# A change to a kernel

A Trainium2 kernel in raw Bass. Each change is traced through the code before it is run; then its result is given, and at the end why.

## The inputs

From the reference program:

~~~python
kernel_name = 'mk_prb_d1_jaxref_r4_e87aea'
_drawn_inputs = setup_inputs
def setup_inputs(seed: int=0):
    np.random.seed(seed)
    _w = jnp.asarray
    def _L0_attn_setup():
        import jax, jax.numpy as jnp
        import numpy as np
        B, S, D = (2, 512, 256)
        H = 16
        DK = 256
        DV = 256
        EPS = 1e-05
        key = jax.random.key(seed)
        k1, k2, k3, k4 = jax.random.split(key, 4)
        x = jax.random.normal(k1, (B, S, D), dtype=jnp.float32)
        Wq = jax.random.normal(k2, (DK, D), dtype=jnp.float32) * 0.02
        Wk = jax.random.normal(k3, (DK, D), dtype=jnp.float32) * 0.02
        Wv = jax.random.normal(k4, (DV, D), dtype=jnp.float32) * 0.02
        return {'x': x, 'Wq': Wq, 'Wk': Wk, 'Wv': Wv}
    _L0_attn_in = _L0_attn_setup()
    def _L0_ffn_setup():
        import jax, jax.numpy as jnp
        import numpy as np
        D_MODEL = 256
        HIDDEN = 1024
        NUM_EXPERTS = 8
        TOP_K = 2
        key = jax.random.key(seed)
        k_x, k_g, k_in, k_out = jax.random.split(key, 4)
        bound_in = 1.0 / HIDDEN
        bound_out = 1.0 / D_MODEL
        x = jax.random.normal(k_x, (2, 512, D_MODEL), dtype=jnp.float32)
        w_gate = jax.random.uniform(k_g, (NUM_EXPERTS, D_MODEL), dtype=jnp.float32, minval=-D_MODEL ** (-0.5), maxval=D_MODEL ** (-0.5))
        w_in = jax.random.uniform(k_in, (NUM_EXPERTS, HIDDEN, D_MODEL), dtype=jnp.float32, minval=-bound_in, maxval=bound_in)
        w_out = jax.random.uniform(k_out, (NUM_EXPERTS, D_MODEL, HIDDEN), dtype=jnp.float32, minval=-bound_out, maxval=bound_out)
        return {'x': x, 'w_gate': w_gate, 'w_in': w_in, 'w_out': w_out}
    _L0_ffn_in = _L0_ffn_setup()
    _d = {'L0_attn_x': _L0_attn_in['x'], 'L0_attn_Wq': _L0_attn_in['Wq'], 'L0_attn_Wk': _L0_attn_in['Wk'], 'L0_attn_Wv': _L0_attn_in['Wv'], 'L0_ffn_w_gate': _L0_ffn_in['w_gate'], 'L0_ffn_w_in': _L0_ffn_in['w_in'], 'L0_ffn_w_out': _L0_ffn_in['w_out']}
    _x0 = _d['L0_attn_x']
    _d['L0_attn_x'] = jax.random.normal(jax.random.fold_in(jax.random.key(seed), 1), (4, 1024, 256), dtype=_x0.dtype)
    del _x0
    return _d
def setup_inputs(seed=0):
    import zlib
    import numpy as np
    out = dict(_drawn_inputs(seed))
    spreads = {}
    factors = {'L0_attn_Wq': 8.0,
     'L0_attn_Wk': 8.0,
     'L0_attn_Wv': 8.0,
     'L0_ffn_w_gate': 22.411,
     'L0_ffn_w_in': 8.0,
     'L0_ffn_w_out': 8.0}
    for name, (base, spread) in spreads.items():
        noise = np.random.default_rng([zlib.crc32(name.encode()), seed]).standard_normal(out[name].shape)
        drawn = base * np.exp(spread * noise) if base else spread * noise
        out[name] = jnp.asarray(drawn.astype(out[name].dtype))
    for name, factor in factors.items():
        out[name] = (out[name] * factor).astype(out[name].dtype)
    return out
~~~

## The kernel

This version passes the check below. Parts that the changes do not touch are left out, as marked.

~~~python
import concourse.bass as bass
from concourse import mybir
from contextlib import ExitStack
FP32 = mybir.dt.float32
FP32R = mybir.dt.float32r
BF16 = mybir.dt.bfloat16
ALU = mybir.AluOpType
ACT = mybir.ActivationFunctionType
AX = mybir.AxisListType
P = 128
EPS = 1e-5
BIG = 3e38
def attention_and_experts(nc, x, wq_t, wk_t, wv_t, wg_t, w_in, w_out_t, out):
    BATCH, S, D = x.shape
    T = BATCH * S
    NT = T // P
    KT = D // P
    HEADS = 16
    DH = D // HEADS
    NB = HEADS * BATCH
    TB = T // NB
    G = D // DH
    POS = TB * G
    NKT = POS // P
# ... lines 25 to 28 left out
    BC = CH // TB
    E, HID, _ = w_in.shape
    HU = HID // 2 // P
    VW = DH + 1
    TERMS = 3
    FR = DH * TERMS
    SR = FR + 2
    ROWS = P // 2
    SLOTS = 4
    TPB = NT // BATCH
    EARLY = BATCH - 1
# ... lines 40 to 45 stand in the diff
    out_v = out.rearrange("a (t p) d -> p (a t) d", p=P)
    qk_d = nc.dram_tensor("qk_d", [G, 2, 2, DH, T], FP32, kind="Internal").ap()
    feat_d = nc.dram_tensor("feat_d", [NB, 2, 2, DH, POS], FP32, kind="Internal").ap()
    v_d = nc.dram_tensor("v_d", [T, 2, NKT * VW], FP32, kind="Internal").ap()
    ctx = ExitStack()
    with ctx:
        def sb(name, shape, dt=FP32):
            return ctx.enter_context(nc.sbuf_tensor(name, shape, dt))
        def sem(name, n=None):
            if n is None:
                return ctx.enter_context(nc.semaphore(name))
            return [ctx.enter_context(nc.semaphore(f"{name}{i}")) for i in range(n)]
        acc = sb("acc", [P, NT, D])
        xn = sb("xn", [P, NT, D])
        mth = sb("mth", [P, KT, E, D], FP32R)
        mtl = sb("mtl", [P, KT, E, D], FP32R)
        wqkh = sb("wqkh", [P, 2, KT, D], FP32R)
        wqkl = sb("wqkl", [P, 2, KT, D], FP32R)
        wvgh = sb("wvgh", [P, KT, D + E], FP32R)
        wvgl = sb("wvgl", [P, KT, D + E], FP32R)
        ident = sb("ident", [P, P])
        onesm = sb("onesm", [P, P])
        xth = sb("xth", [P, SETS, KT, CH], FP32R)
        xtl = sb("xtl", [P, SETS, KT, CH], FP32R)
        stage = sb("stage", [P, 2, 2 * KT, CH])
        wqk = stage[:, 1, 0:2].rearrange("p k t -> p (k t)").rearrange("p (f k d) -> p f k d", f=2, k=KT)
        wvg = stage[:, 1, 2:4].rearrange("p k t -> p (k t)")[:, 0:KT * (D + E)].rearrange("p (k o) -> p k o", k=KT)
        vstage = sb("vstage", [P, TC, 2, NKT, VW])
        st = sb("st", [P, TC, 6])
        part = sb("part", [P, 4, TC])
        mean = sb("mean", [P, TC])
        var = sb("var", [P, TC])
        veps = sb("veps", [P, TC])
        rstd = sb("rstd", [P, TC])
        mhalf = sb("mhalf", [P, 8])
        epst = sb("epst", [P, 8])
        zero = sb("zero", [P, 8])
        lg = sb("lg", [P, NT, E])
        rank = sb("rank", [P, E])
        picks = sb("picks", [P, 4, NT, E])
        eq, oh1, oh2, lm = (picks[:, i] for i in range(4))
        gates = sb("gates", [P, NT, E])
        top1 = sb("top1", [P, NT])
        top2 = sb("top2", [P, NT])
        first = sb("first", [P, NT])
        gap = sb("gap", [P, NT])
        ex = sb("ex", [P, NT])
        gs = sb("gs", [P, NT])
        g1 = sb("g1", [P, NT])
        g2 = sb("g2", [P, NT])
        wp = sb("wp", [P, 4, POS])
        scaled_by = wp[:, 0:2, :].rearrange("p s (e d) -> p s e d", d=D)
        vsum = wp[:, 2, 0:2 * D].rearrange("p (s d) -> p s d", s=2)
        late_scaled = stage[:, 0].rearrange("p k t -> p (k t)").rearrange("p (s e d) -> p s e d", s=2, d=D)
        late_vsum = stage[:, 1, 0].rearrange("p (s d) -> p s d", s=2)
        outs = [stage[:, i // 2, 2 * (i % 2):2 * (i % 2) + 2].rearrange("p k (t d) -> p (k t) d", d=D) for i in range(4)]
        qf = sb("qf", [P, SLOTS, POS], FP32R)
        kf = sb("kf", [P, SLOTS, HALF], FP32R)
        room = [wp[:, i, :] for i in range(4)]
        room += [tokens[:, TC * c:TC * (c + 1), :].rearrange("p t d -> p (t d)") for tokens in (xn, acc) for c in range(NC // 2, NC)]
        win = [r.rearrange("p (h d) -> p h d", h=HU) for r in room[0::2]]
        wout = [r.rearrange("p (h d) -> p h d", h=HU) for r in room[1::2]]
        WS = len(win)
        vb = sb("vb", [P, 2, NKT, VW])
        weights = [picks[:].rearrange("p i t e -> p (i t e)"), vstage[:].rearrange("p t o k v -> p (t o k v)")[:, 0:POS]]
# ... lines 111 to 119 stand in the diff
        bmean = sb("bmean", [P, BATCH, 2])
        bvar = sb("bvar", [P, BATCH])
        brstd = sb("brstd", [P, BATCH])
        bshift = sb("bshift", [P, BATCH])
        ps = ctx.enter_context(nc.psum_tensor("ps", [P, 8, 512], FP32))
# ... lines 125 to 127 left out
        MAX_BANK = (0, 2)
        ST_BANK = (4, 5, 7)
        Y_BANK = (4, 5, 7, 6)
        PV_BANK = 6
        MEAN_BANK = (1, 3)
        w_small = sem("w_small")
        x_in = sem("x_in", NC)
        const_step = sem("const_step")
# ... lines 136 to 163 left out
        y_ready = sem("y_ready", E // 2)
        ff_added = sem("ff_added", BY_VECTOR)
        ff_scaled = sem("ff_scaled", E // 2 - BY_VECTOR)
        ff_step = sem("ff_step")
        ff_sum = sem("ff_sum")
        att_const = sem("att_const")
        feat_in = sem("feat_in", SLOTS)
# ... lines 171 to 174 left out
        pv_evac = sem("pv_evac")
        turn_ready = sem("turn_ready")
        turn_done = sem("turn_done")
        msplit = sem("msplit")
# ... lines 179 to 184 stand in the diff
        fin_pe = sem("fin_pe")
        fin_pool = sem("fin_pool")
        zd_done = sem("zd_done")
        z_done = sem("z_done")
        o_done = sem("o_done")
        o_out = sem("o_out", 4)
        max_turn, row_turn, first_turn = {}, {}, {}
        def next_turn():
            return len(max_turn) + len(row_turn) + len(first_turn)
        for n in range(2):
            for qt in range(NKT):
                max_turn[n, qt] = next_turn()
                if n == 1 and qt == 1:
                    first_turn[0] = next_turn()
        for n in range(NB):
            for qt in range(NKT):
                if n + 2 < NB:
                    max_turn[n + 2, qt] = next_turn()
                if n == 0 and qt == 2:
                    first_turn[1] = next_turn()
# ... lines 205 to 210 stand in the diff
        def y_bank_of(t, j):
            return Y_BANK[j] if t < NT - 1 else PV_BANK
        def feature_loads(n):
            for half in range(2):
                first = half * ROWS
                keys = slice(half * HALF, (half + 1) * HALF)
                yield (qf, slice(first, first + 2 * DH), slice(0, POS),
                       feat_d[n, 0, 0].unsqueeze(0).to_broadcast([2, DH, POS]))
                yield qf, slice(first + 2 * DH, first + FR), slice(0, POS), feat_d[n, 0, 1]
                yield kf, slice(first, first + 2 * DH), slice(0, HALF), feat_d[n, 1, :, :, keys]
                yield kf, slice(first + 2 * DH, first + FR), slice(0, HALF), feat_d[n, 1, 0, :, keys]
        def value_loads(n, par):
            for o in range(2):
                yield (vb[o * TB:(o + 1) * TB, par].rearrange("p k v -> p (k v)"),
                       v_d[bass.ds(n * TB, TB), o, :])
# ... lines 226 to 229 left out
        def _(sp):
            def load_x(c):
                sp.dma_start(acc[:, TC * c:TC * (c + 1), :], x_v[:, TC * c:TC * (c + 1), :]).then_inc(x_in[c], 16)
            def load_weights(e, s):
                i = 2 * e + s
                slot, earlier = i % WS, i - WS
                if earlier >= 0:
                    sp.wait_ge(*((m_ready, KT * (earlier // 2 + 1)) if earlier % 2 else (half_done, earlier // 2 + 1)))
                rows = slice(e * HID + s * HU * P, e * HID + (s + 1) * HU * P)
                for half, w in ((win, w_in), (wout, w_out_t)):
                    sp.dma_start(half[slot], w.rearrange("e h d -> (e h) d")[rows, :]
                                 .rearrange("(p h) d -> p h d", h=HU)).then_inc(w_in_s[slot], 16)
            def qk_out(c):
                for o in range(2 * KT):
                    for half, done in enumerate((qk_hi, qk_lo)):
                        sp.wait_ge(done, 4 * c + o + 1)
                        sp.dma_start(qk_d[o % 2 * G // 2:(o % 2 + 1) * G // 2, o // 2, half, :, c * CH:(c + 1) * CH],
                                     stage[:, half, o, :]).then_inc(qk_stored, 16)
            def regroup(n):
                c = n // BC
                if n % BC == 0:
                    sp.wait_ge(qk_stored, 128 * (c + 1))
# ... lines 252 to 256 left out
            for dst, w in ((wvg[:, :, 0:D], wv_t), (wvg[:, :, D:D + E], wg_t), (wqk[:, 0], wq_t), (wqk[:, 1], wk_t)):
                sp.dma_start(dst, w.rearrange("(k p) o -> p k o", p=P)).then_inc(w_small, 16)
            load_weights(0, 1)
            for e in range(1, E):
# ... lines 261 to 264 left out
                if e == E // 2:
                    qk_out(0)
            sp.wait_ge(m_ready, KT * (E - 2))
# ... lines 268 to 270 left out
            def features(n):
                slot = n % SLOTS
                for dst, rows, columns, source in feature_loads(n):
                    sp.dma_start(dst[rows, slot, columns].bitcast(FP32), source).then_inc(feat_in[slot], 16)
            def values(n):
                par = n % 2
# ... lines 277 to 290 stand in the diff
            sp.wait_ge(att_const, 2)
            sp.wait_ge(m_ready, KT * E)
            for n in range(SLOTS):
                sp.wait_ge(regrouped[n % AHEAD], 16 * (n // AHEAD + 1))
# ... lines 295 to 297 left out
            sp.wait_ge(v_stored, 16 * NC)
            values(0)
            max_rows(0)
            for n in range(NB - 1):
                max_rows(n + 1)
                if n:
                    sp.wait_ge(pv_done, NKT * n)
                values(n + 1)
                if n + AHEAD < NB:
                    regroup(n + AHEAD)
                if n + SLOTS < NB:
                    for half in range(2):
                        sp.wait_ge(st_ready[half], NKT * (n + 1))
                    sp.wait_ge(regrouped[(n + SLOTS) % AHEAD], 16 * ((n + SLOTS) // AHEAD + 1))
                    features(n + SLOTS)
            pieces = [(c, c % 4, 0, TC) for c in range(EARLY * NC // BATCH)]
            pieces += [(c, c % 4, h * TC // 2, TC // 2) for c in range(EARLY * NC // BATCH, NC) for h in range(2)]
            for i, (c, p, t, n) in enumerate(pieces):
                sp.wait_ge(o_done, i + 1)
                sp.dma_start(out_v[:, TC * c + t:TC * c + t + n, :], outs[p][:, t:t + n]).then_inc(o_out[p], 16)
            for p in range(4):
                sp.wait_ge(o_out[p], 16 * sum(slot == p for _, slot, _, _ in pieces))
        @block.gpsimd
# ... lines 321 to 331 stand in the diff
            def scale_of_chunk(c):
                pool.wait_ge(mv_done, 2 * (c + 1))
                nc.gpsimd.tensor_tensor(veps[:], var[:], epst[:, 0:TC], ALU.add).then_inc(veps_done, 1)
                pool.wait_ge(veps_done, c + 1)
                nc.gpsimd.tensor_tensor(rstd[:], veps[:], mhalf[:, 0:TC], ALU.pow).then_inc(rstd_done, 1)
            for c in range(NC // 2):
                scale_of_chunk(c)
            def add_scaled(t):
                tile = acc[:, bass.ds(t, 1), :].rearrange("p o d -> p (o d)")
                scaled, total = sums_of(t)
                for j in range(E // 2 - BY_VECTOR):
                    pool.wait_ge(ff_scaled[j], 2 * (t + 1))
                nc.gpsimd.tensor_tensor(scaled[:, 0:2], scaled[:, 0:2], scaled[:, 2:4], ALU.add).then_inc(ff_step, 1)
                pool.wait_ge(ff_step, 3 * t + 1)
                nc.gpsimd.tensor_tensor(scaled[:, 0], scaled[:, 0], scaled[:, 1], ALU.add).then_inc(ff_step, 1)
                for j in range(BY_VECTOR):
                    pool.wait_ge(ff_added[j], 2 * (t + 1))
                pool.wait_ge(ff_step, 3 * t + 2)
                nc.gpsimd.tensor_tensor(total, total, scaled[:, 0], ALU.add).then_inc(ff_step, 1)
# ... lines 351 to 363 stand in the diff
                    pool.wait_ge(mt_ready, n - 3)
                nc.gpsimd.tensor_tensor(mpart[:, par, 0], negm[:, par], zero[:], ALU.add).then_inc(msplit, 1)
                pool.wait_ge(msplit, 2 * n + 1)
                nc.gpsimd.tensor_tensor(mpart[:, par, 1], negm[:, par], mpart[:, par, 0].bitcast(FP32), ALU.subtract
                                        ).then_inc(msplit, 1)
            for t in range(NT):
                if t % TC == 0 and t // TC + NC // 2 < NC:
                    scale_of_chunk(t // TC + NC // 2)
                add_scaled(t)
                if t == NT - TC - 1:
                    max_halves(0)
                elif t == NT - 2:
                    max_halves(1)
            for n in range(2, NB):
                if n % 2 == 1 and n >= 5:
                    residual((n - 5) // 2)
                max_halves(n)
            def batch_rstd(part, entries):
                pool.wait_ge(fin_d, 7 * part + 6)
                nc.gpsimd.tensor_tensor(brstd[:, entries], bvar[:, entries],
                                        mhalf[:, 0:entries.stop - entries.start], ALU.pow).then_inc(fin_pool, 1)
            batch_rstd(0, slice(0, EARLY))
            residual(NB // 2 - 2)
            residual(NB // 2 - 1)
            batch_rstd(1, slice(EARLY, BATCH))
        @block.scalar
        def _(act):
            act.wait_ge(w_small, 64)
            nc.scalar.copy(wvgh[:], wvg).then_inc(w_hi, 1)
            nc.scalar.copy(wqkh[:], wqk).then_inc(w_hi, 1)
            def m_out(e):
                for dh in range(KT):
                    act.wait_ge(m_ready, KT * e + dh + 1)
                    nc.scalar.copy(mth[:, dh, bass.ds(e, 1), :].rearrange("p o d -> p (o d)"),
                                   ps[:, M_BANK[e % 2][dh], 0:D]).then_inc(mh_done, 1)
            def xt_out(c):
                if c >= SETS:
                    act.wait_ge(y_ready[-1], TC * (c - SETS + 1))
                for kt in range(KT):
                    act.wait_ge(xt_psum, KT * c + kt + 1)
                    nc.scalar.copy(xth[:, c % SETS, kt, :], ps[:, XT_BANK[kt], :]).then_inc(xth_done, 1)
            def v_out(c, t):
# ... lines 406 to 410 left out
                nc.scalar.copy(lg[:, TC * c + t, :], ps[:, bank, D:D + E]).then_inc(v_evac, 1)
                nc.scalar.copy(vstage[:, t, :, :, 0:DH], ps[:, bank, 0:D]
                               .rearrange("p (k o d) -> p o k d", o=2, d=DH)).then_inc(v_evac, 1)
# ... lines 414 to 417 left out
            def second_weight(pair):
                act.wait_ge(gap_done, pair + 1)
                rows = slice(PAIR * TC * pair, PAIR * TC * (pair + 1))
                nc.scalar.activation(ex[:, rows], gap[:, rows], ACT.Exp).then_inc(gexp_done, 1)
            def qk_copy(c, o):
# ... lines 423 to 425 left out
                nc.scalar.copy(stage[:, 0, o, :].bitcast(FP32R), ps[:, PROJECT_BANK[o % 2], :]).then_inc(qk_hi, 1)
            def scale_experts(t, j):
                if j == BY_VECTOR:
                    if t >= 2:
                        act.wait_ge(ff_sum, t - 1)
# ... lines 431 to 461 left out
            for t in range(NT - 1):
# ... lines 463 to 473 left out
                pair, i = divmod(t, PAIR * TC)
                if i == PAIR * TC - 2 and pair + 1 < NC // PAIR:
                    second_weight(pair + 1)
            def exps(n, j, h, b):
                unit = NKT * n + 2 * j + h
                if unit == 2 and b == 0:
                    act.wait_ge(ff_sum, NT - 1)
                act.wait_ge(st_ready[b], unit + 1)
                used = NKT * n + 2 * j + b - len(weights)
                if h == 0 and used >= 0:
                    act.wait_ge(pv_done, used + 1)
                nc.scalar.activation(weight_tile(n, j, b)[:, h * HALF:(h + 1) * HALF], ps[:, ST_BANK[(2 * unit + b) % 3], :],
                                     ACT.Exp).then_inc(exp_done, 1)
            def pv_out(n):
                act.wait_ge(pv_done, NKT * (n + 1))
                groups = 4
                if n + 2 < NB:
# ... lines 491 to 500 stand in the diff
                        exps(n, j, h, b)
                        if n == 0 and b == 1 and BY_VECTOR <= 2 * j + h < E // 2:
# ... lines 503 to 508 stand in the diff
                act.wait_ge(o_done, EARLY * NC // BATCH)
                first_tile = EARLY * TPB + TC * p
                for h in range(2):
                    t = slice(h * TC // 2, (h + 1) * TC // 2)
                    nc.scalar.activation(xn[:, first_tile + t.start:first_tile + t.stop, :], xn[:, first_tile + t.start:first_tile + t.stop, :], ACT.Identity,
                                         bias=bshift[:, EARLY:BATCH], scale=brstd[:, EARLY:BATCH]).then_inc(z_done, 1)
        @block.vector
        def _(dve):
            nc.vector.memset(vstage[:, :, :, :, DH:VW], 1.0).then_inc(ones_done, 1)
            nc.vector.memset(ot[:], 0.0).then_inc(att_const, 1)
            def token_statistics(c):
                dve.wait_ge(x_in[c], 16)
                for t in range(TC):
                    nc.vector.bn_stats(st[:, t, :], acc[:, bass.ds(TC * c + t, 1), :].rearrange("p o d -> p (o d)")
                                       ).then_inc(stats_done, 1)
                dve.wait_ge(stats_done, TC * (c + 1))
                nc.vector.tensor_tensor(part[:, 0], st[:, :, 1], st[:, :, 4], ALU.add).then_inc(part_done, 1)
                nc.vector.tensor_tensor(part[:, 1], st[:, :, 1], st[:, :, 4], ALU.subtract).then_inc(part_done, 1)
                nc.vector.tensor_tensor(part[:, 2], st[:, :, 2], st[:, :, 5], ALU.add).then_inc(part_done, 1)
                dve.wait_ge(part_done, 4 * c + 3)
                nc.vector.tensor_scalar(mean[:], part[:, 0], 0.5, None, ALU.mult).then_inc(mv_done, 1)
                nc.vector.scalar_tensor_tensor(out=part[:, 3], in0=part[:, 1], scalar=0.25, in1=part[:, 1],
                                               op0=ALU.mult, op1=ALU.mult).then_inc(part_done, 1)
                dve.wait_ge(part_done, 4 * c + 4)
                nc.vector.scalar_tensor_tensor(out=var[:], in0=part[:, 2], scalar=1.0 / D, in1=part[:, 3],
                                               op0=ALU.mult, op1=ALU.add).then_inc(mv_done, 1)
            def normalise_tokens(c):
                dve.wait_ge(rstd_done, c + 1)
                if c == NC // 2:
                    dve.wait_ge(m_ready, KT * E)
                for t in range(TC):
                    tile = bass.ds(TC * c + t, 1)
                    nc.vector.tensor_scalar(xn[:, tile, :].rearrange("p o d -> p (o d)"), acc[:, tile, :].rearrange("p o d -> p (o d)"),
                                            mean[:, t:t + 1], rstd[:, t:t + 1], ALU.subtract, ALU.mult).then_inc(xn_done, 1)
# ... lines 543 to 577 left out
            def first_choice(pair):
                rows = slice(PAIR * TC * pair, PAIR * TC * (pair + 1))
                dve.wait_ge(v_evac, 2 * TC * PAIR * (pair + 1))
                pick(rows, lg, top1, oh1)
            def second_choice(pair):
                rows = slice(PAIR * TC * pair, PAIR * TC * (pair + 1))
# ... lines 584 to 586 left out
                nc.vector.tensor_tensor(gap[:, rows], top2[:, rows], top1[:, rows], ALU.subtract).then_inc(gap_done, 1)
            def gate_weights(pair):
                rows = slice(PAIR * TC * pair, PAIR * TC * (pair + 1))
                dve.wait_ge(gexp_done, pair + 1)
# ... lines 591 to 595 left out
                nc.vector.tensor_tensor(gates[:, rows], lm[:, rows], eq[:, rows], ALU.add).then_inc(gates_done, 1)
                dve.wait_ge(gates_done, pair + 1)
            def add_experts(t, j):
                tile = acc[:, bass.ds(t, 1), :].rearrange("p o d -> p (o d)")
                if j == 0 and t >= 2:
                    dve.wait_ge(ff_sum, t - 1)
# ... lines 602 to 604 left out
                for h, total in enumerate((tile, sums_of(t)[1])):
# ... lines 606 to 609 left out
                    if j == 0 and h == 1:
                        nc.vector.tensor_scalar(total, product, gate, None, ALU.mult).then_inc(ff_added[j], 1)
                    else:
                        nc.vector.scalar_tensor_tensor(out=total, in0=product, scalar=gate, in1=total,
                                                       op0=ALU.mult, op1=ALU.add).then_inc(ff_added[j], 1)
            def maxima(n, qt):
                turn = max_turn[n, qt]
                if qt == 0 and n >= 2:
                    dve.wait_ge(msplit, 2 * (n - 1))
                dve.wait_ge(turn_ready, turn + 1)
                b = MAX_BANK[turn % 2]
                nc.vector.tensor_reduce(negm[:, n % 2, qt:qt + 1], ps[:, b:b + 2, :].rearrange("p b c -> p (b c)"),
                                        AX.X, ALU.max, negate=True).then_inc(turn_done, 1)
            def first_rows(n):
                turn = first_turn[n]
                dve.wait_ge(turn_ready, turn + 1)
                nc.vector.tensor_copy(ot[0:2 * NKT, 4:6, n, :], ps[0:2 * NKT, MAX_BANK[turn % 2], 0:P].rearrange("p (g t) -> p g t", t=TB)
                                      ).then_inc(turn_done, 1)
            def normalise(pair):
# ... lines 629 to 639 stand in the diff
                dve.wait_ge(y_done, pair + 1)
                nc.vector.bn_stats(ystat[:, pair, :], xn[:, pair, :]).then_inc(ystat_done, 1)
            token_statistics(0)
            normalise_tokens(0)
# ... lines 644 to 657 left out
            token_statistics(2)
            normalise_tokens(2)
            for o in range(2):
                qk_lo_half(1, o)
# ... lines 662 to 668 stand in the diff
            gate_weights(0)
            token_statistics(3)
            normalise_tokens(3)
            for e in range(5, E):
                m_lo(e)
            for t in range(NT - 1):
                c, i = t // TC + PAIR, t % TC
                for j in range(BY_VECTOR):
                    add_experts(t, j)
                    if c < NC:
                        if i == 0 and j == 0:
                            xt_lo(c)
                        elif i >= 2:
                            qk_lo_half(c, 2 * (i - 2) + j)
                for i_max in range(2 * (t - NT + 2 * TC), 2 * (t - NT + 2 * TC) + (2 if t < NT - 2 else 4)):
                    if i_max >= 0:
                        n, qt = divmod(i_max, NKT)
# ... lines 686 to 692 left out
                pair, i = divmod(t, PAIR * TC)
                if pair + 1 < NC // PAIR:
                    if i == PAIR * TC - 3:
                        first_choice(pair + 1)
                    elif i == PAIR * TC - 2:
                        second_choice(pair + 1)
                    elif i == PAIR * TC - 1:
                        gate_weights(pair + 1)
            for n in range(NB - 2):
                for qt in range(NKT):
                    maxima(n + 2, qt)
                    if n == 0 and qt < BY_VECTOR:
                        add_experts(NT - 1, qt)
                    if n == 0 and qt == E // 2 - 1:
                        dve.wait_ge(ff_scaled[-1], 2 * NT)
                        nc.vector.memset(ps[:, PV_BANK, 0:POS // 4 + P], 0.0).then_inc(att_const, 1)
# ... lines 709 to 717 stand in the diff
                for b in range(entries.start, entries.stop):
                    last_aggr = nc.vector.bn_aggr(bmv[:, b, :], ystat[:, b * TPB:(b + 1) * TPB, :].rearrange("p t s -> p (t s)"))
                last_aggr.then_inc(fin_d, 1)
            def deviations(part, entries):
                n = entries.stop - entries.start
                dve.wait_ge(fin_pe, 2 * part + 1)
                nc.vector.tensor_copy(bmean[:, entries], ps[:, MEAN_BANK[0], 0:2 * n].rearrange("p (b s) -> p b s", s=2)
                                      ).then_inc(fin_d, 1)
                dve.wait_ge(fin_d, 7 * part + 2)
                nc.vector.tensor_tensor(dev2[:, entries], bmv[:, entries, 0], bmean[:, entries, 0],
                                        ALU.subtract).then_inc(fin_d, 1)
                dve.wait_ge(fin_d, 7 * part + 3)
                nc.vector.tensor_tensor(dev2[:, entries], dev2[:, entries], dev2[:, entries], ALU.mult).then_inc(fin_d, 1)
            def variances(part, entries):
                dve.wait_ge(fin_pe, 2 * part + 2)
                nc.vector.tensor_tensor(bvar[:, entries], bmean[:, entries, 1],
                                        ps[:, MEAN_BANK[1], 0:entries.stop - entries.start], ALU.add).then_inc(fin_d, 1)
                dve.wait_ge(fin_d, 7 * part + 5)
                nc.vector.tensor_scalar(bvar[:, entries], bvar[:, entries], EPS, None, ALU.add).then_inc(fin_d, 1)
                dve.wait_ge(fin_pool, part + 1)
                nc.vector.scalar_tensor_tensor(out=bshift[:, entries], in0=bmean[:, entries, 0], scalar=-1.0,
                                               in1=brstd[:, entries], op0=ALU.mult, op1=ALU.mult).then_inc(fin_d, 1)
            early, late = slice(0, EARLY), slice(EARLY, BATCH)
            aggregate(0, early)
            deviations(0, early)
            variances(0, early)
# ... lines 744 to 752 stand in the diff
                                        ALU.mult, ALU.add).then_inc(zd_done, 1)
                dve.wait_ge(zd_done, c + 1)
                if c >= 4:
                    dve.wait_ge(o_out[c % 4], 16)
                nc.vector.tensor_tensor(outs[c % 4], xn[:, TC * c:TC * (c + 1), :], acc[:, TC * c:TC * (c + 1), :], ALU.add).then_inc(o_done, 1)
            normalise(NB // 2 - 1)
            statistics(NB // 2 - 1)
# ... lines 760 to 762 left out
            for p in range(2):
                c = EARLY * NC // BATCH + p
                dve.wait_ge(o_out[c % 4], 16 * (c // 4))
                for h in range(2):
# ... lines 767 to 769 left out
                    nc.vector.tensor_tensor(outs[c % 4][:, t], xn[:, first_tile + t.start:first_tile + t.stop, :], acc[:, first_tile + t.start:first_tile + t.stop, :],
                                            ALU.add).then_inc(o_done, 1)
        @block.tensor
        def _(pe):
# ... lines 774 to 806 left out
            def expert_product(e, s):
                slot = (2 * e + s) % WS
                pe.wait_ge(w_in_s[slot], 32 * ((2 * e + s) // WS + 1))
                for dh in range(KT):
                    if s == 0 and e >= 2:
                        pe.wait_ge(ml_done, KT * (e - 2) + dh + 1)
                    for h in range(HU):
                        last = nc.tensor.matmul(ps[:, M_BANK[e % 2][dh], 0:D], win[slot][:, h, dh * P:(dh + 1) * P],
                                                wout[slot][:, h, :], start=s == 0 and h == 0,
                                                stop=s == 1 and h == HU - 1)
                    if s == 1:
                        last.then_inc(m_ready, 1)
                    elif dh == KT - 1:
# ... lines 820 to 826 stand in the diff
                project_v(0, t)
            for o in range(2):
                project_qk(0, o)
            expert_product(1, 1)
# ... lines 831 to 862 left out
            pe.wait_ge(ml_done, KT * E)
            for t in range(NT - 2 * TC):
                c, i = t // TC + PAIR, t % TC
                for j in range(E // 2):
                    if c < NC:
                        if i == 0 and j == 0:
                            transposes(c)
                        elif i == 1:
                            project_v(c, j)
                        elif i >= 2 and j % 2 == 0:
                            project_qk(c, 2 * (i - 2) + j // 2)
                    y_bank(t, j)
            def half_rows(half, last):
# ... lines 876 to 882 stand in the diff
                    pe.wait_ge(feat_in[u], 128 * (n // SLOTS + 1))
                free_turn(turn)
                for half in halves:
                    rows = half_rows(half, FR)
                    last = nc.tensor.matmul(ps[:, MAX_BANK[turn % 2] + half, :], qf[rows, u, qt * P:(qt + 1) * P],
                                            kf[rows, u, :], start=True, stop=True)
                if halves != (1,):
                    last.then_inc(turn_ready, 1)
            def scores(n, j, h, half):
                u, unit = n % SLOTS, NKT * n + 2 * j + h
                if j == 0 and h == 0:
                    pe.wait_ge(mrow_in[u], 32 * (n // SLOTS + 1))
# ... lines 895 to 899 left out
                rows = half_rows(half, SR)
# ... lines 901 to 909 left out
            def sum_values(n, j, b):
                if j == 0 and b == 0:
                    pe.wait_ge(vb_in[n % 2], 32 * (n // 2 + 1))
                    if n == 0:
                        pe.wait_ge(att_const, 3)
                    if n:
                        pe.wait_ge(pv_evac, n)
                pe.wait_ge(exp_done, 2 * (NKT * n + 2 * j + 1) + b + 1)
                for c in range(4):
                    last = nc.tensor.matmul(ps[32 * c:32 * c + VW, PV_BANK, 0:POS // 4], vb[:, n % 2, j + b * NKT // 2, :],
                                            weight_tile(n, j, b)[:, c * (POS // 4):(c + 1) * (POS // 4)],
                                            start=j == 0 and b == 0, stop=j == NKT // 2 - 1 and b == 1,
                                            tile_position=(0, 32 * c))
                last.then_inc(pv_done, 1)
            def to_token_rows(pair):
                turn = row_turn[pair]
                pe.wait_ge(pv_evac, 2 * pair + 2)
# ... lines 927 to 933 stand in the diff
                source = mpart[:, n % 2].bitcast(FP32).rearrange("p w q -> p (w q)")
                if n < 2:
                    turn = first_turn[n]
                    free_turn(turn)
                    nc.tensor.transpose(ps[0:2 * NKT, MAX_BANK[turn % 2], 0:P], source, ident[:]).then_inc(turn_ready, 1)
                else:
                    nc.tensor.transpose(ps[0:2 * NKT, PV_BANK, 4 * TB:4 * TB + P], source, ident[:]).then_inc(mt_ready, 1)
            def mean_over_partitions(part, entries, which):
                n = entries.stop - entries.start
                if which == 0:
                    pe.wait_ge(fin_d, 7 * part + 1)
                    nc.tensor.matmul(ps[:, MEAN_BANK[0], 0:2 * n], onesm[:], bmv[:, entries, :].rearrange("p b s -> p (b s)"),
                                     start=True, stop=True).then_inc(fin_pe, 1)
                else:
                    pe.wait_ge(fin_d, 7 * part + 4)
                    nc.tensor.matmul(ps[:, MEAN_BANK[1], 0:n], onesm[:], dev2[:, entries], start=True, stop=True
                                     ).then_inc(fin_pe, 1)
            pe.wait_ge(qk_lo, 4 * NC)
            pe.wait_ge(att_const, 2)
            for t in range(NT - 2 * TC, NT - 1):
                for j in range(E // 2):
                    y_bank(t, j)
                    if j % 2 == 1 and (j < BY_VECTOR or t == NT - 2):
                        for i in range(2 * (t - NT + 2 * TC) + j - 1, 2 * (t - NT + 2 * TC) + j + 1):
                            n, qt = divmod(i, NKT)
                            max_scores(n, qt)
                            if n == 1 and qt == 1:
                                maxima_to_rows(0)
            for n in range(NB):
                for j in range(NKT // 2):
                    for h in range(2):
                        crossed_scores(n, j, h)
                        if n == 0 and j < E // 4:
                            y_bank(NT - 1, 2 * j + h)
                        if n == 0 and j == 1 and h == 0:
# ... lines 969 to 978 stand in the diff
                            if n % 2 == 1 and n > 1:
                                to_token_rows((n - 3) // 2)
            for j in range(NKT // 2 - LAG, NKT // 2):
                for b in range(2):
                    sum_values(NB - 1, j, b)
            to_token_rows(NB // 2 - 1)
            for which in range(2):
                mean_over_partitions(1, slice(EARLY, BATCH), which)
# ... lines 987 to 1011 left out
~~~

## The check

Each version is built for the chip and then run in the instruction-level simulator with its race detector on. The run must end, and the outputs must be finite and agree with the reference within bounds. A version can fail by a data race, a semaphore race, a deadlock, NaN or inf, wrong values, a read of memory that it has not written, or a refusal by the build. The simulator fills memory that was never written with NaN and refuses most reads of bytes that still belong to an earlier tile.

## Change 1, to the kernel above

~~~diff
--- before.py
+++ after.py
@@ -40,6 +40,7 @@
     LAG = 2
     AHEAD = 8
     PAIR = 2
+    HELD = 4
     SETS = 3
     BY_VECTOR = E // 4
     x_v = x.rearrange("a (t p) d -> p (a t) d", p=P)
@@ -111,9 +112,11 @@
         weights += [wp[:, i, :] for i in (3, 0, 1, 2)]
         negm = sb("negm", [P, 2, NKT])
         mpart = sb("mpart", [P, 2, 2, NKT], FP32R)
-        ot = sb("ot", [P, 6, 2, TB])
+        ot = sb("ot", [P, 6, HELD, TB])
         rden = sb("rden", [P, 4, 4])
-        att = sb("att", [P, D])
+        rows = sb("rows", [P, 4, 4, VW])
+        minus = sb("minus", [P, 4, 4])
+        att = rows[:].rearrange("p g c v -> p (g c v)")[:, 0:D]
         ystat = sb("ystat", [P, NT, 6])
         bmv = sb("bmv", [P, BATCH, 2])
         dev2 = sb("dev2", [P, BATCH])
@@ -179,6 +182,8 @@
         mt_ready = sem("mt_ready")
         mrow_in = sem("mrow_in", SLOTS)
         rden_done = sem("rden_done")
+        rows_copied = sem("rows_copied")
+        rows_step = sem("rows_step")
         y_done = sem("y_done")
         ystat_done = sem("ystat_done")
         fin_d = sem("fin_d")
@@ -205,6 +210,9 @@
                 if qt == 2 * LAG - 1 and n % 2 == 1 and n > 1:
                     row_turn[(n - 3) // 2] = next_turn()
         row_turn[NB // 2 - 1] = next_turn()
+        copied_turns = [row_turn[pair] for pair in range(NB // 2 - 1)]
+        def served(turn):
+            return turn + 1 - sum(row <= turn for row in copied_turns)
         def sums_of(t):
             late = t >= NT - 2 * TC
             return (late_scaled if late else scaled_by)[:, t % 2], (late_vsum if late else vsum)[:, t % 2]
@@ -277,14 +285,14 @@
                 for dst, source in value_loads(n, par):
                     sp.dma_start(dst, source).then_inc(vb_in[par], 16)
             def max_rows(n):
-                slot, par = n % SLOTS, n % 2
+                slot = n % SLOTS
                 if n < 2:
-                    sp.wait_ge(turn_done, first_turn[n] + 1)
+                    sp.wait_ge(turn_done, served(first_turn[n]))
                 else:
                     sp.wait_ge(pv_evac, n - 1)
                 for half in range(2):
                     first = half * ROWS + FR
-                    sp.dma_start(qf[first:first + 2, slot, :].bitcast(FP32), ot[0:2 * NKT, 4:6, par, :]
+                    sp.dma_start(qf[first:first + 2, slot, :].bitcast(FP32), ot[0:2 * NKT, 4:6, n % HELD, :]
                                  ).then_inc(mrow_in[slot], 16)
             for n in range(AHEAD):
                 regroup(n)
@@ -321,11 +329,11 @@
         def _(pool):
             nc.gpsimd.memset(ident[:], 0.0).then_inc(const_step, 1)
             nc.gpsimd.memset(onesm[:], 1.0 / P).then_inc(const_step, 1)
-            for value, tile in ((-0.5, mhalf), (EPS, epst), (0.0, zero)):
+            for value, tile in ((-0.5, mhalf), (EPS, epst), (0.0, zero), (-1.0, minus)):
                 nc.gpsimd.memset(tile[:], value).then_inc(const_step, 1)
             for e in range(E):
                 nc.gpsimd.memset(rank[:, e:e + 1], float(E - e)).then_inc(const_step, 1)
-            pool.wait_ge(const_step, 5 + E)
+            pool.wait_ge(const_step, 6 + E)
             nc.gpsimd.affine_select(out=ident[:], in_=ident[:], compare_op=ALU.not_equal, fill=1.0,
                                     base=0, pattern=[[-1, P]], channel_multiplier=1).then_inc(const_step, 1)
             nc.gpsimd.memset(kf[:].bitcast(FP32), 1.0).then_inc(att_const, 1)
@@ -351,13 +359,22 @@
                 pool.wait_ge(ff_step, 3 * t + 3)
                 nc.gpsimd.tensor_tensor(tile, tile, total, ALU.add).then_inc(ff_sum, 1)
             def residual(pair):
-                pool.wait_ge(turn_done, row_turn[pair] + 1)
-                nc.gpsimd.tensor_tensor(xn[:, bass.ds(pair, 1), :].rearrange("p o d -> p (o d)"),
-                                        xn[:, bass.ds(pair, 1), :].rearrange("p o d -> p (o d)"),
-                                        att[:], ALU.add).then_inc(y_done, 1)
+                tile = xn[:, bass.ds(pair, 1), :].rearrange("p o d -> p (o d)")
+                if pair == NB // 2 - 1:
+                    pool.wait_ge(turn_done, served(row_turn[pair]))
+                    nc.gpsimd.tensor_tensor(tile, tile, att, ALU.add).then_inc(y_done, 1)
+                    return
+                pool.wait_ge(rows_copied, pair + 1)
+                nc.gpsimd.tensor_tensor(rden[:], rows[:, :, :, DH], minus[:], ALU.pow).then_inc(rows_step, 1)
+                pool.wait_ge(rows_step, 2 * pair + 1)
+                nc.gpsimd.tensor_tensor(rows[:, :, :, 0:DH], rows[:, :, :, 0:DH],
+                                        rden[:].unsqueeze(3).to_broadcast([P, 4, 4, DH]), ALU.mult).then_inc(rows_step, 1)
+                pool.wait_ge(rows_step, 2 * pair + 2)
+                tile = xn[:, bass.ds(pair, 1), :].rearrange("p o (c g d) -> p (o g) c d", c=4, g=4)
+                nc.gpsimd.tensor_tensor(tile, tile, rows[:, :, :, 0:DH], ALU.add).then_inc(y_done, 1)
             def max_halves(n):
                 par = n % 2
-                pool.wait_ge(turn_done, max_turn[n, NKT - 1] + 1)
+                pool.wait_ge(turn_done, served(max_turn[n, NKT - 1]))
                 if n in (2, 3):
                     pool.wait_ge(turn_ready, first_turn[n - 2] + 1)
                 elif n > 3:
@@ -491,10 +508,17 @@
                     act.wait_ge(mt_ready, n + 1)
                     act.wait_ge(mrow_in[n % SLOTS], 32 * (n // SLOTS + 1))
                     groups = 6
-                if n >= 2:
-                    act.wait_ge(turn_ready, row_turn[n // 2 - 1] + 1)
-                nc.scalar.copy(ot[:, 0:groups, n % 2, :], ps[:, PV_BANK, 0:groups * TB].rearrange("p (g t) -> p g t", t=TB)
+                if n >= HELD:
+                    act.wait_ge(turn_ready, row_turn[(n - HELD) // 2] + 1)
+                nc.scalar.copy(ot[:, 0:groups, n % HELD, :], ps[:, PV_BANK, 0:groups * TB].rearrange("p (g t) -> p g t", t=TB)
                                ).then_inc(pv_evac, 1)
+            def copy_rows(pair):
+                turn = row_turn[pair]
+                act.wait_ge(turn_ready, turn + 1)
+                if pair:
+                    act.wait_ge(y_done, pair)
+                nc.scalar.copy(rows[:], ps[:, MAX_BANK[turn % 2], :].rearrange("p (g c v) -> p g c v", g=4, c=4)[:, :, :, 0:VW]
+                               ).then_inc(rows_copied, 1)
             for n in range(NB):
                 for j in range(NKT // 2):
                     for h, b in ((0, 0), (0, 1), (1, 0), (1, 1)):
@@ -503,6 +527,8 @@
                             scale_experts(NT - 1, 2 * j + h)
                         if (j, h, b) == (LAG - 1, 1, 0) and n:
                             pv_out(n - 1)
+                    if j == LAG - 1 and n % 2 == 1 and n > 1:
+                        copy_rows((n - 3) // 2)
             pv_out(NB - 1)
             act.wait_ge(fin_d, 14)
             for p in range(2):
@@ -629,11 +655,10 @@
                 turn = row_turn[pair]
                 o = ps[:, MAX_BANK[turn % 2], :].rearrange("p (g c v) -> p g c v", g=4, c=4)
                 dve.wait_ge(turn_ready, turn + 1)
+                dve.wait_ge(y_done, pair)
                 nc.vector.reciprocal(rden[:], o[:, :, :, DH]).then_inc(rden_done, 1)
-                dve.wait_ge(rden_done, pair + 1)
-                if pair:
-                    dve.wait_ge(y_done, pair)
-                nc.vector.tensor_tensor(att[:].rearrange("p (c g d) -> p g c d", c=4, g=4), o[:, :, :, 0:DH],
+                dve.wait_ge(rden_done, 1)
+                nc.vector.tensor_tensor(att.rearrange("p (c g d) -> p g c d", c=4, g=4), o[:, :, :, 0:DH],
                                         rden[:].unsqueeze(3).to_broadcast([P, 4, 4, DH]), ALU.mult
                                         ).then_inc(turn_done, 1)
             def statistics(pair):
@@ -662,7 +687,7 @@
             m_lo(3)
             for o in range(2, 4):
                 qk_lo_half(1, o)
-            dve.wait_ge(const_step, 6 + E)
+            dve.wait_ge(const_step, 7 + E)
             first_choice(0)
             second_choice(0)
             m_lo(4)
@@ -709,9 +734,7 @@
                     if n == 0 and qt == 2:
                         first_rows(1)
                     if n % 2 == 1 and n > 1:
-                        if qt == 2 * LAG - 1:
-                            normalise((n - 3) // 2)
-                        elif qt == NKT - 1:
+                        if qt == NKT - 1:
                             statistics((n - 3) // 2)
             def aggregate(part, entries):
                 dve.wait_ge(ystat_done, TPB * entries.stop)
@@ -744,9 +767,7 @@
             dve.wait_ge(ff_sum, NT)
             dve.wait_ge(fin_d, 7)
             for c in range(EARLY * NC // BATCH):
-                if c == BATCH - 1:
-                    normalise(NB // 2 - 2)
-                elif c == BATCH:
+                if c == BATCH:
                     statistics(NB // 2 - 2)
                 b = c * BATCH // NC
                 nc.vector.tensor_scalar(xn[:, TC * c:TC * (c + 1), :], xn[:, TC * c:TC * (c + 1), :], brstd[:, b:b + 1], bshift[:, b:b + 1],
@@ -820,7 +841,7 @@
                         last.then_inc(half_done, 1)
             for s in range(2):
                 expert_product(0, s)
-            pe.wait_ge(const_step, 6 + E)
+            pe.wait_ge(const_step, 7 + E)
             transposes(0)
             expert_product(1, 0)
             for t in range(TC):
@@ -876,7 +897,10 @@
                 return slice(half * ROWS, half * ROWS + last)
             def free_turn(turn):
                 if turn >= 2:
-                    pe.wait_ge(turn_done, turn - 1)
+                    if turn - 2 in copied_turns:
+                        pe.wait_ge(rows_copied, copied_turns.index(turn - 2) + 1)
+                    else:
+                        pe.wait_ge(turn_done, served(turn - 2))
             def max_scores(n, qt, halves=(0, 1)):
                 u, turn = n % SLOTS, max_turn[n, qt]
                 if qt == 0:
@@ -927,7 +951,7 @@
                 free_turn(turn)
                 for g in range(4):
                     last = nc.tensor.transpose(ps[:, MAX_BANK[turn % 2], g * P:(g + 1) * P],
-                                               ot[:, g].rearrange("p b t -> p (b t)"), ident[:])
+                                               ot[:, g, 2 * pair % HELD:2 * pair % HELD + 2].rearrange("p b t -> p (b t)"), ident[:])
                 last.then_inc(turn_ready, 1)
             def maxima_to_rows(n):
                 pe.wait_ge(msplit, 2 * (n + 1))
@@ -969,10 +993,11 @@
                             maxima_to_rows(1)
                         if n == NB - 2 and j in (1, 3) and h == 0:
                             mean_over_partitions(0, slice(0, EARLY), j // 2)
-                        if j >= LAG:
-                            sum_values(n, j - LAG, h)
-                        elif n:
-                            sum_values(n - 1, NKT // 2 + j - LAG, h)
+                        for b in range(2 * h):
+                            if j >= LAG:
+                                sum_values(n, j - LAG, b)
+                            elif n:
+                                sum_values(n - 1, NKT // 2 + j - LAG, b)
                         if n and j == LAG - 1 and h == 1:
                             if n + 1 < NB:
                                 maxima_to_rows(n + 1)
~~~

### Trace

1. The hunks in order.
 - HELD = 4; `ot` grows to [P,6,4,TB].
 - New `rows` [P,4,4,VW] and `minus` [P,4,4]; `att` becomes a view of `rows`.
 - Semaphores `rows_copied` and `rows_step` are added.
 - `copied_turns` and `served` renumber `turn_done`.
 - `max_rows` reads `ot` slot n % HELD.
 - Pool adds a memset of `minus`, so `const_step` counts rise by one.
 - `residual` now divides and adds on Pool, except for the last pair; `max_halves` uses `served`.
 - ACT: `pv_out` uses slot n % HELD, and `copy_rows` is new.
 - DVE: `normalise` remains for the last pair only.
 - PE: `free_turn`, `to_token_rows` and the `sum_values` order change.

2. Sizes. S = 1024, BATCH = 4, T = 4096, NT = 32, D = 256, DH = 16, NB = 64, TB = 64, G = 16, POS = 1024, NKT = 8, VW = 17. `ot` goes from 6·2·64·4 = 3072 to 6144 bytes. `rows` is 272·4 = 1088, `minus` is 64, and the old `att` gave back 1024. Growth is about 3.2 KB. The total cannot be formed from the printed lines, and the growth is small. `att` takes 256 of the 272 elements of `rows`, so it fits.

3. `const_step`. Increments: ident, onesm, four tiles and E = 8 ranks give 14 = 6+E; affine_select makes 7+E. Pool waits 6+E; DVE and PE wait 7+E. All three printed waits moved. Any other user of the count lies in left-out lines. The initial `ot` memset covers all four slots, so the transposes read written bytes.

4. `served`. `turn_done` gets increments from `maxima`, `first_rows` and the last `normalise`, all on DVE. With `copied_turns` removed, the value after turn t is t+1 minus the copied turns ≤ t, which is `served(t)`. DVE order: maxima in turn order, with `first_rows(0)` in a left-out stretch and `first_rows(1)` after `maxima(2,2)`, matching `next_turn`. The last row turn follows every other one; served = total − 31. This agrees.

5. Row turns. `row_turn[(n-3)//2]` is allocated for odd n ≥ 3 at qt = 2·LAG−1 = 3, after `max_turn[n+2,3]`. Pairs run 0..30 for n = 3..63, and `row_turn[31]` is last. For n = 63 there is no max turn, so `row_turn[30]` directly follows the preceding turns. `copied_turns` has pairs 0..30, and `copy_rows((n-3)//2)` is called on ACT for n = 3..63 odd: 31 copies, in order. The index equals the pair, so `free_turn` waits for `rows_copied` ≥ pair+1, correctly.

6. Turn alternation. A max turn takes two banks, (0,1) or (2,3). A row turn uses one bank, MAX_BANK[turn%2]. `free_turn(turn)` waits for turn−2. `served(turn-2)` covers DVE turns; for a row turn, the ACT copy. Could PE reuse a bank two turns on, when an older DVE turn of the same parity is unserved? Each bank's turns form a chain through turn−2, each served before the next is issued, so by induction all are.

7. Does DVE keep up? `maxima(turn)` waits `turn_ready` ≥ turn+1. `turn_ready` is incremented by PE in turn order, row turns included, so the count is right. `copy_rows` waits for `turn_ready` ≥ turn+1. `first_rows` is unaffected.

8. Is the bank `copy_rows` reads written where read? The transposes write 4·128 = 512 columns; the view "(g c v)" with g = 4, c = 4 gives v = 32, and 0:17 is taken. Transposed `ot[:, g, 2 slots]` is [128, 2·64] to 128 rows of (b,t). Column p = 32c+v. Correct as before. `2*pair % HELD` is 0 or 2, the slots of units 2·pair and 2·pair+1.

9. `ot` lifetime. `pv_out(n)` for n ≥ 4 waits `turn_ready` ≥ `row_turn[(n-4)//2]`+1. Slot n%4 last held unit n−4 of pair (n−4)//2: its PE transpose is complete. The other reader is the `max_rows` DMA of `ot[0:16,4:6,n%HELD]`. `max_rows(m)` waits `pv_evac` ≥ m−1 for m ≥ 2, meaning `pv_out(m-2)` must have run; its groups 4:6 are written into slot (m−2)%HELD. Question: does the reader use the same slot? `pv_out(n)` writes rows for unit n+2 into slot n % 4, while `max_rows(m)` reads `m % HELD`. With m = n+2, the slot written is (m−2)%4, and the slot read is m%4. Under the old modulus 2 both are equal; under 4 they differ by two.

10. Could the mt rows concern a different unit? `maxima_to_rows(n)` for n ≥ 2 transposes `mpart[:, n%2]` into PV_BANK columns 4·TB.. and increments `mt_ready`. It is called as `maxima_to_rows(n+1)` at unit n, j = LAG−1, h = 1. There `pv_out(n-1)` follows on ACT. At unit n the maxima of n+1 go into the bank, and `pv_out(n-1)` moves them: with k = n−1, unit k+2. `mt_ready` confirms: Pool's `pool.wait_ge(mt_ready, n - 3)` for n > 3 frees the parity, and ACT's `mt_ready` ≥ k+1 for k = 0 is the first transpose, unit 2. So `pv_out(0)` puts unit 2's maxima into slot 0, groups 4:6.

11. Values by hand. `max_rows(0)` and `max_rows(1)` read slots 0 and 1, which `first_rows` writes as `ot[..., n, :]` with n = 0, 1. That is right. `max_rows(2)` waits `pv_evac` ≥ 1 and reads slot 2, groups 4:6. At that time slot 2 holds only the zeros of `ot`'s memset; `pv_out(2)`, its first writer, needs `sum_values(2)`. So unit 2's features get 0 as the subtracted maxima. `max_rows(6)` waits `pv_evac` ≥ 5, i.e. `pv_out(4)`, which wrote slot 0; it reads slot 2, last written by `pv_out(2)`, with unit 4's maxima. `max_rows(63)` reads slot 3 where `pv_out(61)` wrote slot 1.

12. The consequence. Units 2 and 3 use a zero shift; unit m ≥ 4 uses unit m−2's negated maxima. A shift is constant per query row, so it cancels in the division by the ones column, unless exp overflows or underflows. Finite or not depends on the score scale. Weights Wq, Wk are 0.02·8 = 0.16; normalised x gives q, k entries of standard deviation 0.16·16 = 2.56. With DH = 16, q·k has standard deviation about 6.55·4 = 26 before scaling. Whether the weights carry 1/√DH is not printed. Unscaled, a row's maximum over 1024 keys is about 85 for a typical query and reaches beyond 150 for large ones; exp passes fp32's limit at 88.7. Scaled by 1/4, the maxima are about 20 to 45, and a wrong shift cancels almost exactly.

13. Is there also a race? `max_rows(2)` reads slot 2 after `pv_evac` ≥ 1, while ACT may run `pv_out(2)`. `pv_out(2)` has groups = 6 and waits `mt_ready` ≥ 3 and `mrow_in[2]` ≥ 32 for n = 2 (n % SLOTS = 2, 32·(0+1)). That is exactly completion of `max_rows(2)`. The neighbouring line is written for unit n, so the read precedes the overwrite. For n = 6: `mrow_in[2]` ≥ 64 is `max_rows(6)`. So every read is ordered before the later write, and after `pv_out(m-4)`, since `pv_evac` ≥ m−1. No race there; for n ≥ 62, groups = 4 leaves 4:6 alone.

14. Remaining places. `residual`: `rden` from `rows` by `pow` −1 on Pool, all SBUF; `rows_step` two per pair, waits 2·pair+1 and +2. The tile view "(o g) c d" labels the strides: "(c g d)" with dims (o g), c, d gives [P,4,4,16], matching `rows`. `copy_rows(pair)` waits `y_done` ≥ pair, freeing `rows`. Pool `residual((n-5)//2)` at odd n ≥ 5 comes before `max_halves(n)`; `rows_copied` for pair 0 arises at unit 3 on ACT, needing max turns up to (5,3), and `msplit` for 4: no cycle visible. The last `normalise` waits `y_done` ≥ 31 before writing `rden` and `att`. The new PE order issues sums twice at h = 1, after ACT can have made b = 0 and 1.

15. Weighing. The finding is certain on each schedule: `max_rows` takes a slot two away from where `pv_out` wrote. The shifts of units 2 and 3 are zero, and later units use another unit's maxima. With unscaled scores, exp overflows to inf and inf/inf gives NaN. With scaled scores, the error cancels. The scale is not printed, yet the care taken to split maxima and the factor 8 point to large scores; the forecast is a non-finite value, with finite mistakes second.

Verdict before the run: it produces NaN or inf (chance of passing: 16 in 100).

### Result

The version was refused by the build.

~~~text
AssertionError: ran out of SBUF while allocating tensor ot (dt.float32[128, 6, 4, 64]); need 6144B, have 5952B (base=223392, top=229344)
  line 1034, in kernel: build(nc, arrays, arrays["x"].shape)
  line 1016, in build: attention_and_experts(nc, *args, result)
  line 115, in attention_and_experts: ot = sb("ot", [P, 6, HELD, TB])
  line 54, in sb: return ctx.enter_context(nc.sbuf_tensor(name, shape, dt))
~~~

## Trying a fix

The message gives `ot` a need of 6144 bytes per partition and 5952 left between base 223392 and top 229344. `HELD = 4` doubled `ot`. From `ot` on, the printed tiles need 8256 bytes unpadded: 6144, 64, 1088, 64, 768 and 128. So 2304 must be found, not just the 192 that `ot` lacks. Dead projection weights can lend it: `vb` (1088) into `wvgh`, `rows` (1088) and `ystat` (768) into `wqkh`. This keeps all four slots; a smaller `HELD` would undo the change. Steps 9 to 11 name a second fault, still hidden: `max_rows` must read slot (n - 2) % HELD from n = 2 on. In `residual`, the "(o g)" grouping is only `g`, since `o` has size 1; plain indexing gives the same view.

~~~diff
--- before.py
+++ after.py
@@ -108,5 +108,5 @@
         wout = [r.rearrange("p (h d) -> p h d", h=HU) for r in room[1::2]]
         WS = len(win)
-        vb = sb("vb", [P, 2, NKT, VW])
+        vb = wvgh[:].bitcast(FP32).rearrange("p k o -> p (k o)")[:, 0:2 * NKT * VW].rearrange("p (s k v) -> p s k v", s=2, k=NKT)
         weights = [picks[:].rearrange("p i t e -> p (i t e)"), vstage[:].rearrange("p t o k v -> p (t o k v)")[:, 0:POS]]
         weights += [wp[:, i, :] for i in (3, 0, 1, 2)]
@@ -115,8 +115,9 @@
         ot = sb("ot", [P, 6, HELD, TB])
         rden = sb("rden", [P, 4, 4])
-        rows = sb("rows", [P, 4, 4, VW])
+        spent = wqkh[:].bitcast(FP32).rearrange("p f k d -> p (f k d)")
+        rows = spent[:, 0:16 * VW].rearrange("p (g c v) -> p g c v", g=4, c=4)
         minus = sb("minus", [P, 4, 4])
         att = rows[:].rearrange("p g c v -> p (g c v)")[:, 0:D]
-        ystat = sb("ystat", [P, NT, 6])
+        ystat = spent[:, 16 * VW:16 * VW + NT * 6].rearrange("p (t s) -> p t s", s=6)
         bmv = sb("bmv", [P, BATCH, 2])
         dev2 = sb("dev2", [P, BATCH])
@@ -293,5 +294,5 @@
                 for half in range(2):
                     first = half * ROWS + FR
-                    sp.dma_start(qf[first:first + 2, slot, :].bitcast(FP32), ot[0:2 * NKT, 4:6, n % HELD, :]
+                    sp.dma_start(qf[first:first + 2, slot, :].bitcast(FP32), ot[0:2 * NKT, 4:6, (n if n < 2 else n - 2) % HELD, :]
                                  ).then_inc(mrow_in[slot], 16)
             for n in range(AHEAD):
@@ -371,5 +372,5 @@
                                         rden[:].unsqueeze(3).to_broadcast([P, 4, 4, DH]), ALU.mult).then_inc(rows_step, 1)
                 pool.wait_ge(rows_step, 2 * pair + 2)
-                tile = xn[:, bass.ds(pair, 1), :].rearrange("p o (c g d) -> p (o g) c d", c=4, g=4)
+                tile = xn[:, pair, :].rearrange("p (c g d) -> p g c d", c=4, g=4)
                 nc.gpsimd.tensor_tensor(tile, tile, rows[:, :, :, 0:DH], ALU.add).then_inc(y_done, 1)
             def max_halves(n):
~~~

The three views free 2944 bytes against 2304 missing, so about 640 remain for padding. `vb` is loaded after `v_stored` reaches 16 * NC, likely behind every `project_v`; `rows` and `ystat` are written long after ACT and DVE evacuated the last projection. `pv_out(k)` overwrites what `max_rows(k - 2)` read, and `pv_done` follows PE's wait for that load. The remaining risks are left-out uses of the lent weights and faults in the changed schedule that the build refusal hid. Chance of passing: 70 in 100.

The patched version was refused by the build.

~~~text
DOES NOT COMPILE: [INTERNAL_ERROR] [NCC_INLA001] Unhandled exception with message: === BIR verification failed ===
Reason: Instruction output is consumed by FP32r matmult I-7838 but is not rounded to FP32r
Instruction: I-1843
Opcode: TensorTensor
Instruction Source: (TensorTensor: I-1843)Source Kernel "kernel:"File "kernel.py",line 371
Output index: 0
Argument AP:
Access Pattern: [[1024,128],[17,16],[1,16]]
Offset: 0
Memory Location: {wqkh}@SB<0,114816>(128x4096)#Internal DebugInfo: <wqkh||[128, 2, 2, 256]>
[cut]
~~~

### A second try, on top of the first

The allocation fault is gone: the message is a later build check, its tail cut. The first patch fell short. Pool's `tensor_tensor` over `rows` (pattern 17 by 16 at offset 0 of `wqkh`) writes plain FP32 into bytes that an FP32r matmul consumes, and the build demands rounded output there. ACT and DVE writes of `rows` and `ystat` are likely refused too; rounding them would cost accuracy. `vb` can stay, filled by DMA as `qf` is. So `rows` returns to its own tile and `ystat` goes into FP32 `lg`, spent after the last choice. The 1024 bytes still needed come from `ot`: only groups 0:4 need `HELD` slots, so the maxima get a two-slot tile, which also restores their old n % 2 numbering.

~~~diff
--- before.py
+++ after.py
@@ -113,11 +113,11 @@
         negm = sb("negm", [P, 2, NKT])
         mpart = sb("mpart", [P, 2, 2, NKT], FP32R)
-        ot = sb("ot", [P, 6, HELD, TB])
+        ot = sb("ot", [P, 4, HELD, TB])
+        shifts = sb("shifts", [P, 2, 2, TB])
         rden = sb("rden", [P, 4, 4])
-        spent = wqkh[:].bitcast(FP32).rearrange("p f k d -> p (f k d)")
-        rows = spent[:, 0:16 * VW].rearrange("p (g c v) -> p g c v", g=4, c=4)
+        rows = sb("rows", [P, 4, 4, VW])
         minus = sb("minus", [P, 4, 4])
         att = rows[:].rearrange("p g c v -> p (g c v)")[:, 0:D]
-        ystat = spent[:, 16 * VW:16 * VW + NT * 6].rearrange("p (t s) -> p t s", s=6)
+        ystat = lg[:].rearrange("p t e -> p (t e)")[:, 0:NT * 6].rearrange("p (t s) -> p t s", s=6)
         bmv = sb("bmv", [P, BATCH, 2])
         dev2 = sb("dev2", [P, BATCH])
@@ -186,4 +186,5 @@
         rows_copied = sem("rows_copied")
         rows_step = sem("rows_step")
+        shift_done = sem("shift_done")
         y_done = sem("y_done")
         ystat_done = sem("ystat_done")
@@ -294,5 +295,5 @@
                 for half in range(2):
                     first = half * ROWS + FR
-                    sp.dma_start(qf[first:first + 2, slot, :].bitcast(FP32), ot[0:2 * NKT, 4:6, (n if n < 2 else n - 2) % HELD, :]
+                    sp.dma_start(qf[first:first + 2, slot, :].bitcast(FP32), shifts[0:2 * NKT, :, n % 2, :]
                                  ).then_inc(mrow_in[slot], 16)
             for n in range(AHEAD):
@@ -512,5 +513,9 @@
                 if n >= HELD:
                     act.wait_ge(turn_ready, row_turn[(n - HELD) // 2] + 1)
-                nc.scalar.copy(ot[:, 0:groups, n % HELD, :], ps[:, PV_BANK, 0:groups * TB].rearrange("p (g t) -> p g t", t=TB)
+                if groups > 4:
+                    nc.scalar.copy(shifts[0:2 * NKT, :, n % 2, :], ps[0:2 * NKT, PV_BANK, 4 * TB:groups * TB]
+                                   .rearrange("p (g t) -> p g t", t=TB)).then_inc(shift_done, 1)
+                    act.wait_ge(shift_done, n + 1)
+                nc.scalar.copy(ot[:, :, n % HELD, :], ps[:, PV_BANK, 0:4 * TB].rearrange("p (g t) -> p g t", t=TB)
                                ).then_inc(pv_evac, 1)
             def copy_rows(pair):
@@ -651,5 +656,5 @@
                 turn = first_turn[n]
                 dve.wait_ge(turn_ready, turn + 1)
-                nc.vector.tensor_copy(ot[0:2 * NKT, 4:6, n, :], ps[0:2 * NKT, MAX_BANK[turn % 2], 0:P].rearrange("p (g t) -> p g t", t=TB)
+                nc.vector.tensor_copy(shifts[0:2 * NKT, :, n, :], ps[0:2 * NKT, MAX_BANK[turn % 2], 0:P].rearrange("p (g t) -> p g t", t=TB)
                                       ).then_inc(turn_done, 1)
             def normalise(pair):
~~~

From `ot` on the need is 6464 bytes against 5952 + 1088 from `vb`, leaving 576. No compute engine now writes plain FP32 into a lent FP32R tile. `pv_out` raises `pv_evac` only after `shift_done` covers the extra copy, and its wait on `mrow_in` again protects the slot that `max_rows(n)` read. Risks are the check's view of DMA into `wvgh`, a left-out late use of `lg`, and races in the new schedule. Chance of passing: 70 in 100.

The patched version passed the check.

The pass confirms that the space now suffices and that `vb`, filled by DMA, may lie in `wvgh`; it proves neither the "(o g)" edit nor the maxima fix alone, and the patched version was not run on a chip. The patch cures the fault for the check, giving up four slots for the maxima. "The 1024 bytes still needed" is false: 448 were. The first try's sentence on `pv_out(k)` and `max_rows(k - 2)` holds only from k = 4: `pv_out(0)` and `pv_out(1)` overwrite what `max_rows(0)` and `max_rows(1)` read, and wait for those loads through `mrow_in`. A smaller `HELD` would take back only the extra slots of `ot`, not the work moved to Pool and ACT. That `lg` and `wvgh` were spent rested partly on left-out lines.

## Why change 1 failed

Every `sb` tensor stays allocated to the end, so the sum of all shapes decides, whatever is dead; the first tensor that does not fit stops the build. Before the change, `ot` and all after it took 5056 bytes unrounded, leaving 896 spare.

On a chip. The build refuses this version, so no program exists and nothing reaches a chip.

The trace in hindsight. Step 2 went wrong: "The total cannot be formed from the printed lines, and the growth is small." It can be formed. `xth` rows are copied from `ps[:, XT_BANK[kt], :]`, so CH is 512; the `wout` views have HU = 4 rows of D = 256, so TC is 4; the score output gives HALF = 512. The tensors up to `mpart` then sum to 206816 bytes, and `ot` with the rest to 215072. The Trainium skill's SBUF page gives about 208 KiB usable, which is about 2,200 bytes too few even before rounding; the old total was 211872.

Steps 9 to 11 found a real second fault in the code, which no run showed alone: `max_rows` reads `n % HELD` where `pv_out` wrote slot (n − 2) % HELD. The patched version does not have it: `pv_out` and `max_rows` both use n % 2 in `shifts`. Step 15's NaN could not be reached in a version that the build refused, and rested on a score scale that step 12 admits is unknown.

To carry over. When a change enlarges buffers in a kernel that keeps all its SBUF tensors alive, add up every `sb` shape against the usable 208 KiB, recovering hidden sizes from the slices and views that use them. A growth of about 3 KiB is not small when the old total lies about 1 KiB under the limit. Before lending a dead tensor's bytes, check its dtype and who reads it as well as its lifetime.
